# A change to a kernel

A Trainium2 kernel in raw Bass. Each change is traced through the code before it is run; then its result is given, and at the end why.

## The inputs

From the reference program:

~~~python
kernel_name = 'mk_macaron_d2_jaxref_r8_d09a91'
~~~

The reference program's inputs, by name, type and shape:

~~~text
L0_attn_x: float32 [2, 1024, 128]
L0_attn_W_Q: float32 [128, 128]
L0_attn_W_K: float32 [128, 128]
L0_attn_W_V: float32 [128, 128]
L0_attn_W_O: float32 [128, 128]
L0_ffn_Wg: float32 [128, 8]
L0_ffn_W_in: float32 [8, 128, 512]
L0_ffn_W_out: float32 [8, 256, 128]
L1_attn_ln1_g: float32 [128]
L1_attn_ln1_b: float32 [128]
L1_attn_in_W: float32 [128, 256]
L1_attn_in_b: float32 [256]
L1_attn_dw_W: float32 [128, 1, 3]
L1_attn_dw_b: float32 [128]
L1_attn_dt_W: float32 [128, 128]
L1_attn_dt_b: float32 [128]
L1_attn_b_W: float32 [128, 128]
L1_attn_b_b: float32 [128]
L1_attn_c_W: float32 [128, 128]
L1_attn_c_b: float32 [128]
L1_attn_a_log: float32 [128]
L1_attn_d_skip: float32 [128]
L1_attn_out_W: float32 [128, 128]
L1_attn_out_b: float32 [128]
L1_attn_ln2_g: float32 [128]
L1_attn_ln2_b: float32 [128]
L1_attn_f1_W: float32 [128, 256]
L1_attn_f1_b: float32 [256]
L1_attn_f2_W: float32 [256, 128]
L1_attn_f2_b: float32 [128]
L1_ffn_w_ln1: float32 [128]
L1_ffn_Wq: float32 [128, 1024]
L1_ffn_Wkva: float32 [128, 48]
L1_ffn_Wkvb: float32 [16, 512]
L1_ffn_Wo: float32 [1024, 128]
L1_ffn_w_ln2: float32 [128]
L1_ffn_Wgate: float32 [128, 8]
L1_ffn_expert_bias: float32 [8]
L1_ffn_Wg: float32 [8, 128, 64]
L1_ffn_Wu: float32 [8, 128, 64]
L1_ffn_Wd: float32 [8, 64, 128]
L1_ffn_sWg: float32 [1, 128, 64]
L1_ffn_sWu: float32 [1, 128, 64]
L1_ffn_sWd: float32 [1, 64, 128]
~~~

## The kernel

This version passes the check below. Parts that the changes do not touch are left out, as marked.

~~~python
from contextlib import ExitStack
import numpy as np
import concourse.bass as bass
from concourse import mybir
F32 = mybir.dt.float32
F16 = mybir.dt.float16
BF16 = mybir.dt.bfloat16
ALU = mybir.AluOpType
ACT = mybir.ActivationFunctionType
AX = mybir.AxisListType
P = 128
B, S, D = 2, 1024, 128
T = B * S
TT = 512
NT = T // TT
NTT = T // P
H = 16
QUAD = 4
NQ = H // QUAD
NN = B * NQ
KT = S // P
HD0 = D // H
E = 8
F0 = 256
CAP = -(-2 * T * 5 // (E * 4))
ROPE, NOPE, LAT = 32, 32, 16
I1 = 64
EPS = 1e-5
BIG = 1e30
CROW = 96
STEPS = KT * QUAD
SLOPE_PIECES = 3
UNITS = []
# ... lines 34 to 41 left out
def ring_plan(tail, ahead, build):
    plan = []
# ... lines 44 to 47 left out
                 enumerate((h, k) for h in range(2) for k in ("rope", "swap"))]
        plan += [(6 + 6 * h, "lat", h) for h in range(2)]
    if ahead:
        first, last = 5, 26
        plan += [(first + i * (last - first) // len(UNITS), "unit", u) for i, u in enumerate(UNITS)]
        plan.append((28, "turn", 0))
    return [p for _, p in sorted(enumerate(plan), key=lambda e: (e[1][0], e[0]))]
def build_program(nc, a, out):
    with ExitStack() as ctx:
        def sb(name, shape, dt=F32):
            return ctx.enter_context(nc.sbuf_tensor(name, shape, dt))
        def sem(name):
            return ctx.enter_context(nc.semaphore(name))
        XT = sb("XT", [P, T])
        XN = sb("XN", [P, T])
        YA = sb("YA", [P, T])
        QS = sb("QS", [P, H, S], F16)
        KS = sb("KS", [P, H, S], F16)
        PR = sb("PR", [P, 2, QUAD, S])
        VS = sb("VS", [P, KT, QUAD, 32])
        OS = sb("OS", [P, S])
        ON = sb("ON", [P, S])
        RD = sb("RD", [P, KT * QUAD])
        RX = sb("RX", [P, S])
        HL = sb("HL", [P, 4, T], F16)
        WM = sb("WM", [P, 6144])
        QSf = QS[:, :, :].rearrange("p h s -> p (h s)").bitcast(F32)
# ... lines 75 to 78 left out
        at = [0]
# ... lines 80 to 98 left out
        colp = sb("colp", [P, 20])
# ... lines 100 to 105 left out
        identb = sb("identb", [P, P], BF16)
        maskqk = sb("maskqk", [P, P], BF16)
        maskkq = sb("maskkq", [P, P], BF16)
        lower = sb("lower", [P, P], BF16)
        onesb = sb("onesb", [P, P], BF16)
        sel0 = sb("sel0", [P, P])
        sel1 = sb("sel1", [P, P])
        desc = sb("desc", [P, E])
        epsc = sb("epsc", [P, 4])
        BM = sb("BM", [P, 2, QUAD, KT])
        M4 = sb("M4", [P, QUAD * KT])
        CT = sb("CT", [QUAD * KT, P], F16)
        rt = PRf[:, 5120:7680].rearrange("p (n c) -> p n c", n=10)
        ohb = sb("ohb", [P, 256], BF16)
        gT = sb("gT", [P, P])
        def pr_part(o, n):
            return PRf[:, o:o + n]
        NSQ = pr_part(0, 2048).rearrange("p (a t) -> p a t", a=NT)
        NRS = pr_part(2048, 4096).rearrange("p (a b t) -> p a b t", a=NT, b=2)
        GB = pr_part(0, 8192).rearrange("p (a e t) -> p a e t", a=2, e=E)
        HLf = HL[:, :, :].rearrange("p a t -> p (a t)").bitcast(F32)
        GE = HLf[:, 0:1024].rearrange("p (a t) -> p a t", a=2)
        HID = HLf[:, 1024:2560].rearrange("p (a t) -> p a t", a=3)
        XS = HLf[:, 2560:3584].rearrange("p (a t) -> p a t", a=2)
        HGL = HLf[:, 2560:4096].rearrange("p (a t) -> p a t", a=3)
        KH, KL = OS[:, :].bitcast(F16), ON[:, :].bitcast(F16)
        V0 = YA[:, :].rearrange("p (i c) -> p i c", i=NTT)
        VL = sb("VL", [P, NTT, LAT])
        BT = sb("BT", [P, 4, TT])
        XP = QSf[:, 0:2 * (S + 2)].rearrange("p (b s) -> p b s", b=B)
        MX = QSf[:, 2560:2560 + T]
        SG = QSf[:, 5120:5120 + T]
        DTm = KSf[:, 0:T]
        BTm = KSf[:, T:2 * T]
        CTm = KSf[:, 2 * T:3 * T]
        DEC = KSf[:, 3 * T:4 * T]
        ST_ = pr_part(5120, T)
        TMP = BT[:, :, :]
        F1 = OS[:, :].rearrange("p (a t) -> p a t", a=2)
        w_inp = sb("w_inp", [P, 2, P])
        w_dbc = sb("w_dbc", [P, 3, P])
        w_outp = sb("w_outp", [P, P])
        w_f1 = sb("w_f1", [P, 2, P])
        w_f2 = sb("w_f2", [P, 2, P])
        ps = [ctx.enter_context(nc.psum_tensor(f"ps{i}", [P, 2, TT], F32)) for i in range(4)]
        def bank(i):
            return ps[i // 2][:, i % 2, :]
        RING = (4, 5)
        OUTP = ps[3]
        gate_d = [nc.dram_tensor(f"gates{k}", (E, T), F32, kind="Internal").ap() for k in range(4)]
        parts_d = nc.dram_tensor("parts", (B, 4, P, S), F16, kind="Internal").ap()
        s_x0 = sem("s_x0")
        s_w = sem("s_w")
        s_wm = sem("s_wm")
        s_wl = sem("s_wl")
        s_const = sem("s_const")
# ... lines 162 to 165 left out
        s_mean, s_xc, s_sq, s_var = sem("s_mean"), sem("s_xc"), sem("s_sq"), sem("s_var")
        s_rs, s_xn, s_lg, s_va = sem("s_rs"), sem("s_xn"), sem("s_lg"), sem("s_va")
        s_rpe, s_rdv, s_rac = sem("s_rpe"), sem("s_rdv"), sem("s_rac")
        s_gw, s_gb, s_xs = sem("s_gw"), sem("s_gb"), sem("s_xs")
        s_ag, s_ge, s_hid, s_out = sem("s_ag"), sem("s_ge"), sem("s_hid"), sem("s_out")
        s_hg = sem("s_hg")
        s_zero = sem("s_zero")
# ... lines 173 to 190 left out
        s_sp, s_sa, s_sd, s_so = sem("s_sp"), sem("s_sa"), sem("s_sd"), sem("s_so")
# ... lines 192 to 198 left out
            def up(self, ins):
                ins.then_inc(self.s, 1)
                self.n = self.n + 1
            def wait(self):
                self.eng.wait_ge(self.s, self.n)
            def link(self, ins):
                self.up(ins)
                self.wait()
# ... lines 207 to 209 left out
        def tsl(t, n=TT):
            return bass.ds(t * n, n)
        def sp_load(sp):
# ... lines 213 to 227 left out
            for dst, src in ((wqn, a["wqn"]), (wkb, a["wkb"]), (won, a["won"])):
                sp.dma_start(dst, src).then_inc(s_wc, 16)
        N_WFIRST = 16 * 13
        def load_moe_weights(sp):
            sp.dma_start(w_in, a["W_in"].rearrange("e p f -> p e f")).then_inc(s_wm, 16)
            sp.dma_start(w_out, a["W_out"].rearrange("e (c p) o -> p e c o", p=P)).then_inc(s_wm, 16)
        N_CONST = 12
        def pool_const(pool):
            ch = Chain(pool, s_pool)
            for m in (identf, sel0, sel1):
                ch.up(pool.memset(m[:, :], 0.0))
            for m in (identb, maskqk, maskkq):
                ch.up(pool.memset(m[:, :], 0.0))
            ch.up(pool.memset(lower[:, :], 1.0))
            ch.wait()
            for m in (identf, identb):
                pool.affine_select(out=m[:, :], in_=m[:, :], compare_op=ALU.not_equal, fill=1.0, base=0,
                                   pattern=[[-1, P]], channel_multiplier=1).then_inc(s_const, 1)
            pool.affine_select(out=maskqk[:, :], in_=maskqk[:, :], compare_op=ALU.is_ge, fill=-BIG, base=0,
                               pattern=[[-1, P]], channel_multiplier=1).then_inc(s_const, 1)
            pool.affine_select(out=maskkq[:, :], in_=maskkq[:, :], compare_op=ALU.is_ge, fill=-BIG, base=0,
                               pattern=[[1, P]], channel_multiplier=-1).then_inc(s_const, 1)
            pool.affine_select(out=lower[:, :], in_=lower[:, :], compare_op=ALU.is_gt, fill=0.0, base=0,
                               pattern=[[1, P]], channel_multiplier=-1).then_inc(s_const, 1)
            for m, r in ((sel0, HD0), (sel1, LAT)):
                pool.affine_select(out=m[:, :].rearrange("p (j c) -> p j c", j=QUAD),
                                   in_=m[:, :].rearrange("p (j c) -> p j c", j=QUAD),
                                   compare_op=ALU.not_equal, fill=1.0, base=-r,
                                   pattern=[[-32, QUAD], [0, 32]], channel_multiplier=1).then_inc(s_const, 1)
            pool.memset(onesb[:, :], 1.0).then_inc(s_const, 1)
            pool.memset(mean_w[:, :], 1.0 / D).then_inc(s_const, 1)
            pool.memset(ones1[:, :], 1.0).then_inc(s_const, 1)
            pool.memset(BM[:, :, :, :], -3e38).then_inc(s_const, 1)
            for e in range(E):
                ins = pool.memset(desc[:, e:e + 1], float(E - e))
            pool.memset(epsc[:, 0:1], EPS)
            ins = pool.memset(epsc[:, 1:2], EPS * EPS)
            ins.then_inc(s_const, 1)
# ... lines 266 to 277 left out
        def norm_src(mode):
            return YA if mode in ("rms", "ln2") else XT
# ... lines 280 to 314 left out
        def act_norm(act, k, mode, ch):
# ... lines 316 to 325 left out
            for t in range(NT):
                act.wait_ge(s_va, 4 * k + t + 1)
                if n == 2:
                    ch.wait()
                act.activation(NRS[:, t, 0:n, :], NRS[:, t, 0:n, :], ACT.Exp, scale=-0.5).then_inc(s_rs, 1)
        def pe_router(pe, r, kn, w, bias, cap):
            pe.wait_ge(s_xn, 4 * (kn + 1))
            for i in range(NTT):
                o = bank(0)[:, i * E:(i + 1) * E]
                ins = pe.matmul(o, XN[:, i * P:(i + 1) * P], w, start=True, stop=not bias)
                if bias:
                    ins = pe.matmul(o, ones1[0:1, :], brow[0:1, :], start=False, stop=True)
            ins.then_inc(s_rpe, 1)
            if cap:
                pe.wait_ge(s_rdv, 3 * r + 2)
                pe.matmul(bank(1)[:, 0:256], lower[:, :], ohb[:, :], start=True, stop=True)
                pe.matmul(bank(2)[:, 0:256], onesb[:, :], ohb[:, :], start=True, stop=True).then_inc(s_rpe, 1)
            pe.wait_ge(s_rdv, 3 * r + 3)
            ins = pe.transpose(bank(3)[:, 0:P], rt[:, 0, 0:P], identf[:, :])
            ins.then_inc(s_rpe, 1 if cap else 2)
        def act_router(act, r):
            act.wait_ge(s_rdv, 3 * r + 1)
            act.activation(rt[:, 1, 0:P], rt[:, 0, 0:P], ACT.Exp).then_inc(s_rac, 1)
        def dve_router(dve, r, cap, ch):
            def v3(i, o=0):
                return rt[:, i, o:o + P].rearrange("p (i e) -> p i e", e=E)
            def over_e(x):
                return x.unsqueeze(2).to_broadcast([P, NTT, E])
            m = [rt[:, 9, 16 * q:16 * q + 16] for q in range(8)]
            dve.wait_ge(s_rpe, 3 * r + 1)
            lg = bank(0)[:, 0:P].rearrange("p (i e) -> p i e", e=E)
            ch.link(dve.tensor_reduce(m[0], lg, AX.X, ALU.max))
            dve.tensor_tensor(v3(0), lg, over_e(m[0]), ALU.subtract).then_inc(s_rdv, 1)
            dve.wait_ge(s_rac, r + 1)
            ch.link(dve.tensor_reduce(m[1], v3(1), AX.X, ALU.add))
            ch.link(dve.reciprocal(m[2], m[1]))
            ch.link(dve.tensor_tensor(v3(2), v3(1), over_e(m[2]), ALU.mult))
            def best(p, w, oh):
                ch.link(dve.tensor_reduce(m[3], p, AX.X, ALU.max))
                ch.link(dve.tensor_tensor(w, p, over_e(m[3]), ALU.is_equal))
                ch.link(dve.tensor_tensor(w, w, desc[:, :].unsqueeze(1).to_broadcast([P, NTT, E]), ALU.mult))
                ch.link(dve.tensor_reduce(m[4], w, AX.X, ALU.max))
                ch.link(dve.tensor_tensor(oh, w, over_e(m[4]), ALU.is_equal))
            best(v3(2), v3(3), v3(4, 0))
            ch.link(dve.scalar_tensor_tensor(out=v3(5), in0=v3(4, 0), scalar=-2.0, in1=v3(2),
                                             op0=ALU.mult, op1=ALU.add))
            best(v3(5), v3(3), v3(4, P))
            oh = rt[:, 4, :]
            if cap:
                dve.tensor_copy(ohb[:, :], oh).then_inc(s_rdv, 1)
                dve.wait_ge(s_rpe, 3 * r + 2)
                ch.link(dve.tensor_copy(rt[:, 5, :], bank(2)[:, 0:256]))
                src = 5
                for step, dst in ((8, 6), (16, 7), (32, 6), (64, 7), (128, 6)):
                    ch.up(dve.tensor_copy(rt[:, dst, 0:step], rt[:, src, 0:step]))
                    ch.link(dve.tensor_tensor(rt[:, dst, step:256], rt[:, src, step:256],
                                              rt[:, src, 0:256 - step], ALU.add))
                    src = dst
                ch.link(dve.tensor_tensor(rt[:, 7, :], rt[:, 6, :], rt[:, 5, :], ALU.subtract))
                ch.link(dve.tensor_tensor(rt[:, 7, :], rt[:, 7, :], bank(1)[:, 0:256], ALU.add))
                ch.link(dve.scalar_tensor_tensor(out=rt[:, 8, :], in0=rt[:, 7, :], scalar=float(CAP), in1=oh,
                                                 op0=ALU.is_lt, op1=ALU.mult))
                kept = rt[:, 8, :]
            else:
                ch.up(dve.tensor_copy(rt[:, 8, 0:8], oh[:, 0:8]))
                dve.tensor_copy(ohb[:, 0:8], oh[:, 0:8]).then_inc(s_rdv, 1)
                kept = oh
            ch.wait()
            ch.link(dve.tensor_tensor(rt[:, 5, 0:P], kept[:, 0:P], kept[:, P:256], ALU.add))
            ch.link(dve.tensor_tensor(v3(5), v3(5), v3(2), ALU.mult))
            ch.link(dve.tensor_reduce(m[5], v3(5), AX.X, ALU.add))
            if cap:
                ch.link(dve.tensor_scalar(m[5], m[5], 1e-9, None, ALU.max))
            ch.link(dve.reciprocal(m[6], m[5]))
            dve.tensor_tensor(rt[:, 0, 0:P].rearrange("p (e i) -> p i e", e=E), v3(5), over_e(m[6]),
                              ALU.mult).then_inc(s_rdv, 1)
            dve.wait_ge(s_rpe, 3 * r + 3)
            dve.tensor_copy(gT[:, :], bank(3)[:, 0:P]).then_inc(s_hg, 1)
        def sp_gates(sp, r, halves):
            sp.wait_ge(s_hg, r + 1)
            sp.dma_start(gate_d[r].rearrange("e (i t) -> (e i) t", t=P), gT[:, :]).then_inc(s_gw, 16)
            sp.wait_ge(s_gw, 16 * (r + 1))
            for t in range(NT):
                if t >= 2:
                    sp.wait_ge(s_xs, 4 * r + t - 1)
                if halves:
                    for h in range(2):
                        src = gate_d[r].rearrange("(g h) t -> h g t", h=2)[h:h + 1, :, t * TT:(t + 1) * TT]
                        sp.dma_start(GB[64 * h:64 * h + 64, t % 2, 0:4, :],
                                     src.to_broadcast([64, 4, TT])).then_inc(s_gb, 16)
                else:
                    src = gate_d[r].unsqueeze(0)[:, :, t * TT:(t + 1) * TT]
                    sp.dma_start(GB[:, t % 2, :, :], src.to_broadcast([P, E, TT])).then_inc(s_gb, 32)
                sp.wait_ge(s_gb, 32 * (4 * r + t + 1))
        ST0 = 2 * E
        ST1 = 5
        def ag_base(r):
            return (0, NT * ST0, 2 * NT * ST0, 2 * NT * ST0 + NT * ST1)[r]
        def pairbank(u, g):
            return bank(2 + 2 * (u % 3) + g)
        XSB = (0, NT * E, 2 * NT * E, 2 * NT * E)
        s_xg = sem("s_xg")
        def pool_moe0(pool, r):
            for t in range(NT):
                pool.wait_ge(s_gb, 32 * (4 * r + t + 1))
                for e in range(E):
                    n = t * E + e
                    if n >= 2:
                        pool.wait_ge(s_ag, ag_base(r) + 2 * (n - 1))
                    ins = pool.tensor_tensor(XS[:, n % 2, :], XN[:, tsl(t)], GB[:, t % 2, e, :], ALU.mult)
                    ins.then_inc(s_xg, 1)
                    if r == 0 and E <= n < E + H:
                        if n == E:
                            pool.wait_ge(s_compd, 2)
                        pool.memset(QS[:, n - E, :].bitcast(F32), 0.0).then_inc(s_zero, 1)
                pool.wait_ge(s_xg, XSB[r] + (t + 1) * E)
                pool.memset(epsc[:, 3:4], 0.0).then_inc(s_xs, 1)
# ... lines 443 to 486 left out
        def rows1(g):
            return P if g < 4 else I1
# ... lines 489 to 519 left out
        def hgl_base(r):
            return (r - 2) * NT * ST1
# ... lines 522 to 538 left out
        def pool_moe1(pool, r):
            base = ag_base(r)
            for u in range(NT * ST1):
                t, g = u // ST1, u % ST1
                n = rows1(g)
                if g == 0:
                    pool.wait_ge(s_gb, 32 * (4 * r + t + 1))
                pool.wait_ge(s_hgl, hgl_base(r) + u + 1)
                if u >= 3:
                    pool.wait_ge(s_out, base + u - 2)
                if g < 4:
                    pool.tensor_tensor(HID[:, u % 3, :], HGL[:, u % 3, :], GB[:, t % 2, g, :],
                                       ALU.mult).then_inc(s_hid, 1)
                else:
                    pool.tensor_copy(HID[0:n, u % 3, :], HGL[0:n, u % 3, :]).then_inc(s_hid, 1)
                if g == 4:
                    pool.wait_ge(s_hid, base + u + 1)
                    pool.memset(epsc[:, 3:4], 0.0).then_inc(s_xs, 1)
# ... lines 557 to 561 left out
        def quad_builds(m):
            return [(kind, m, h) for h in range(2) for kind in ("rope", "swap", "lat")]
        PROLOGUE = ([("qk", w, 2 * b_ + t) for b_ in range(B) for w in range(2) for t in range(2)]
# ... lines 565 to 571 left out
        TAIL = [("den", 0)] + [("spread", h) for h in range(2)] + [("proj", h) for h in range(2)]
# ... lines 573 to 602 left out
        STK = (6 * 16, 4 * 16)
# ... lines 604 to 879 left out
        KDMA = 16 * 6
        ZERO = (2 * H + 3, 2 * H + 3 + 3, 2 * H + 3 + 6)
        def pool_attn_setup(pool, k):
            if k:
                pool.wait_ge(s_xup, setup_after[k])
                pool.memset(KS[:, B:2 * B, :].rearrange("p h s -> p (h s)").bitcast(F32), 0.0).then_inc(s_zero, 1)
                pool.wait_ge(s_zero, ZERO[k] - 2)
                pool.memset(KS[CROW:CROW + 1, 0:B, :].rearrange("p h s -> p (h s)"), -1.0).then_inc(s_zero, 1)
                pool.wait_ge(s_zero, ZERO[k] - 1)
                pool.memset(VS[:, :, :, LAT:LAT + 1].rearrange("p a j c -> p (a j) c"), 1.0).then_inc(s_zero, 1)
                pool.wait_ge(s_zero, ZERO[k])
                return
            for h in range(H):
                pool.memset(KS[:, h, :].bitcast(F32), 0.0).then_inc(s_zero, 1)
            pool.memset(VS[:, :, :, :].rearrange("p a j c -> p (a j c)"), 0.0).then_inc(s_zero, 1)
            pool.wait_ge(s_zero, H + 1)
            pool.memset(KS[CROW:CROW + 1, :, :].rearrange("p h s -> p (h s)"), -1.0).then_inc(s_zero, 1)
            pool.wait_ge(s_zero, H + 2)
            pool.memset(VS[:, :, :, HD0:HD0 + 1].rearrange("p a j c -> p (a j) c"), 1.0).then_inc(s_zero, 1)
# ... lines 899 to 1079 left out
        N_WL = 16 * 10
# ... lines 1081 to 1092 left out
            act.copy(w_lat[:, :, :].rearrange("p g m -> p (g m)"), bank(6)).then_inc(s_compd, 1)
            act.wait_ge(s_comp, 2)
            act.copy(wo1[:, :, :].rearrange("p g m -> p (g m)"), bank(7)).then_inc(s_compd, 1)
        def pe_scan(pe, kn):
            for t in range(NT):
                if t == 0:
                    pe.wait_ge(s_xn, 4 * (kn + 1))
                else:
                    pe.wait_ge(s_sa, 2 * t)
                pe.matmul(bank(0), w_inp[:, 0, :], XN[:, tsl(t)], start=True, stop=True)
                pe.matmul(bank(1), w_inp[:, 1, :], XN[:, tsl(t)], start=True, stop=True).then_inc(s_sp, 1)
            for t in range(NT):
                pe.wait_ge(s_sd, 1 + t // 2)
                if t:
                    pe.wait_ge(s_so, t)
                for w in range(3):
                    ins = pe.matmul(bank(2 + w), w_dbc[:, w, :], MX[:, tsl(t)], start=True, stop=True)
                ins.then_inc(s_sp, 1)
            for t in range(NT):
                pe.wait_ge(s_sd, 3 + t // 2)
                if t >= 2:
                    pe.wait_ge(s_ya, 4 + t - 1)
                pe.matmul(bank(5 + t % 2), w_outp[:, :], DTm[:, tsl(t)], start=True, stop=True).then_inc(s_sp, 1)
        def act_scan(act, ch):
            for t in range(NT):
                b_, o = divmod(t * TT, S)
                act.wait_ge(s_sp, t + 1)
                act.activation(XP[:, b_, 1 + o:1 + o + TT], bank(0), ACT.Identity,
                               bias=colp[:, C_INB0:C_INB0 + 1]).then_inc(s_sa, 1)
                act.activation(SG[:, tsl(t)], bank(1), ACT.Sigmoid, bias=colp[:, C_INB1:C_INB1 + 1]).then_inc(s_sa, 1)
            ch.link(act.activation(colw[:, 2:3], colp[:, C_A:C_A + 1], ACT.Exp))
            ch.link(act.mul(colw[:, 3:4], colw[:, 2:3], -1.0))
            for t in range(NT):
                act.wait_ge(s_sp, NT + t + 1)
                ch.up(act.activation(BTm[:, tsl(t)], bank(3), ACT.Tanh, bias=colp[:, C_BB:C_BB + 1]))
                ch.up(act.activation(CTm[:, tsl(t)], bank(4), ACT.Tanh, bias=colp[:, C_CB:C_CB + 1]))
                ch.link(act.activation(DEC[:, tsl(t)], bank(2), ACT.Abs, bias=colp[:, C_DTB:C_DTB + 1]))
                ch.link(act.activation(DEC[:, tsl(t)], DEC[:, tsl(t)], ACT.Exp, scale=-1.0))
                act.activation(DEC[:, tsl(t)], DEC[:, tsl(t)], ACT.Ln, bias=1.0).then_inc(s_sa, 1)
            for t in range(NT):
                act.wait_ge(s_so, t + 1)
                act.activation(DEC[:, tsl(t)], DTm[:, tsl(t)], ACT.Exp, scale=colw[:, 3:4]).then_inc(s_sa, 1)
        def dve_scan(dve, kn, ch):
            def col(c):
                return colp[:, c:c + 1]
            dve.wait_ge(s_xn, 4 * (kn + 1))
            for b_ in range(B):
                ch.up(dve.memset(XP[:, b_, 0:1], 0.0))
                ch.up(dve.memset(XP[:, b_, S + 1:S + 2], 0.0))
            for b_ in range(B):
                dve.wait_ge(s_sa, 4 * (b_ + 1))
                ch.wait()
                m = MX[:, b_ * S:(b_ + 1) * S]
                ch.link(dve.tensor_scalar(m, XP[:, b_, 1:S + 1], col(C_DW1), col(C_DWB), ALU.mult, ALU.add))
                ch.link(dve.scalar_tensor_tensor(out=m, in0=XP[:, b_, 0:S], scalar=col(C_DW0), in1=m,
                                                 op0=ALU.mult, op1=ALU.add))
                dve.scalar_tensor_tensor(out=m, in0=XP[:, b_, 2:S + 2], scalar=col(C_DW2), in1=m,
                                         op0=ALU.mult, op1=ALU.add).then_inc(s_sd, 1)
            for t in range(NT):
                dve.wait_ge(s_sa, 2 * NT + t + 1)
                ch.link(dve.tensor_scalar(DTm[:, tsl(t)], bank(2), col(C_DTB), 0.0, ALU.add, ALU.max))
                dve.tensor_tensor(DTm[:, tsl(t)], DTm[:, tsl(t)], DEC[:, tsl(t)], ALU.add).then_inc(s_so, 1)
            for b_ in range(B):
                c = slice(b_ * S, (b_ + 1) * S)
                dve.wait_ge(s_sa, 3 * NT + 2 * (b_ + 1))
                dve.wait_ge(s_so, NT)
                ch.link(dve.tensor_tensor(BTm[:, c], BTm[:, c], DTm[:, c], ALU.mult))
                ch.link(dve.tensor_tensor(BTm[:, c], BTm[:, c], MX[:, c], ALU.mult))
                ch.link(dve.tensor_tensor_scan(ST_[:, c], DEC[:, c], BTm[:, c], 0.0, ALU.mult, ALU.add))
                ch.link(dve.tensor_tensor(ST_[:, c], ST_[:, c], CTm[:, c], ALU.mult))
                ch.link(dve.scalar_tensor_tensor(out=ST_[:, c], in0=MX[:, c], scalar=col(C_DSK), in1=ST_[:, c],
                                                 op0=ALU.mult, op1=ALU.add))
                dve.tensor_tensor(DTm[:, c], ST_[:, c], SG[:, c], ALU.mult).then_inc(s_sd, 1)
            for t in range(NT):
                dve.wait_ge(s_sp, 2 * NT + t + 1)
                dve.scalar_tensor_tensor(out=YA[:, tsl(t)], in0=bank(5 + t % 2), scalar=col(C_OB),
                                         in1=YA[:, tsl(t)], op0=ALU.add, op1=ALU.add).then_inc(s_ya, 1)
        def pe_ffn(pe, kn):
            pe.wait_ge(s_xn, 4 * (kn + 1))
            for t in range(NT):
                if t:
                    pe.wait_ge(s_sa, 4 * NT + 2 * t)
                pe.matmul(bank(0), w_f1[:, 0, :], XN[:, tsl(t)], start=True, stop=True)
                pe.matmul(bank(1), w_f1[:, 1, :], XN[:, tsl(t)], start=True, stop=True).then_inc(s_sp, 1)
                pe.wait_ge(s_sa, 4 * NT + 2 * (t + 1))
                if t >= 2:
                    pe.wait_ge(s_xup, xup_base["scan", 0] + t - 1)
                pe.matmul(bank(2 + t % 2), w_f2[:, 0, :], F1[:, 0, :], start=True, stop=False)
                pe.matmul(bank(2 + t % 2), w_f2[:, 1, :], F1[:, 1, :], start=False, stop=True).then_inc(s_sp, 1)
        def act_ffn(act):
            for t in range(NT):
                act.wait_ge(s_sp, 3 * NT + 2 * t + 1)
                for c in range(2):
                    act.activation(F1[:, c, :], bank(c), ACT.Gelu,
                                   bias=colp[:, C_F1B0 + c:C_F1B0 + c + 1]).then_inc(s_sa, 1)
        def dve_ffn(dve, ch):
            for t in range(NT):
                dve.wait_ge(s_sp, 3 * NT + 2 * (t + 1))
                ch.link(dve.scalar_tensor_tensor(out=YA[:, tsl(t)], in0=bank(2 + t % 2),
                                                 scalar=colp[:, C_F2B:C_F2B + 1], in1=YA[:, tsl(t)],
                                                 op0=ALU.add, op1=ALU.add))
                dve.tensor_tensor(XT[:, tsl(t)], XT[:, tsl(t)], YA[:, tsl(t)], ALU.add).then_inc(s_xup, 1)
        def pe_store(pe):
            pe.wait_ge(s_xup, xup_base["end", 0])
            for i in range(NTT):
                ins = pe.transpose(bank(i // 4)[:, (i % 4) * P:(i % 4 + 1) * P], XT[:, i * P:(i + 1) * P], identf[:, :])
# ... lines 1199 to 1215 left out
        def _(sp):
            sp_load(sp)
            sp_gates(sp, 0, False)
            sp_attn(sp, 0)
            sp.wait_ge(s_xup, 12)
            sp_gates(sp, 1, False)
            sp_last_weights(sp)
            sp_attn(sp, 1)
            sp_gates(sp, 2, True)
            sp_attn(sp, 2)
            sp_gates(sp, 3, True)
            sp_store(sp)
        @block.gpsimd
        def _(pool):
            pool_const(pool)
            ch = Chain(pool, s_pool)
            ch.n = 7
            pool_attn_setup(pool, 0)
            pool_moe0(pool, 0)
            pool_attn(pool, 0, ch)
            pool_moe0(pool, 1)
            pool_attn_setup(pool, 1)
            pool_attn(pool, 1, ch)
            pool_moe1(pool, 2)
            pool_attn_setup(pool, 2)
            pool_attn(pool, 2, ch)
            pool_moe1(pool, 3)
        @block.scalar
        def _(act):
            ch = Chain(act, s_act)
            act.wait_ge(s_const, N_CONST)
            act_norm(act, 0, "plain", ch)
            act_router(act, 0)
            act_comp(act)
            act_moe0(act, 0)
            act_norm(act, 1, "plain", ch)
            act_attn(act, 0)
            act_norm(act, 2, "plain", ch)
            act_router(act, 1)
            act_moe0(act, 1)
            act_norm(act, 3, "fused", ch)
            act_attn(act, 1)
            act_norm(act, 4, "rms", ch)
            act_router(act, 2)
            act_moe1(act, 2)
            act_norm(act, 5, "fused", ch)
            act_scan(act, ch)
            act_norm(act, 6, "ln2", ch)
            act_ffn(act)
            act_norm(act, 7, "fused", ch)
            act_attn(act, 2)
            act_norm(act, 8, "rms", ch)
            act_router(act, 3)
            act_moe1(act, 3)
# ... lines 1270 to 1300 left out
        def _(dve):
            ch = Chain(dve, s_dve)
            dve_load(dve)
            dve.wait_ge(s_const, N_CONST)
            dve.wait_ge(s_w, N_WFIRST)
            dve_norm(dve, 0, "plain")
            dve_router(dve, 0, True, ch)
            dve_moe0(dve, 0)
            dve_norm(dve, 1, "plain")
            dve_attn(dve, 0, ch)
            dve_norm(dve, 2, "plain")
            dve_router(dve, 1, True, ch)
            dve_moe0(dve, 1)
            dve_norm(dve, 3, "fused", w=colw[:, 0:1])
            dve_attn(dve, 1, ch)
            dve_norm(dve, 4, "rms", w=colw[:, 1:2])
            dve_router(dve, 2, False, ch)
            dve_moe1(dve, 2, ch)
            dve_norm(dve, 5, "fused", w=colp[:, C_L1G:C_L1G + 1], b=colp[:, C_L1B:C_L1B + 1], ch=ch)
            dve_scan(dve, 5, ch)
            dve_norm(dve, 6, "ln2", w=colp[:, C_L2G:C_L2G + 1], b=colp[:, C_L2B:C_L2B + 1], ch=ch)
            dve_ffn(dve, ch)
            dve_norm(dve, 7, "fused", w=colw[:, 0:1])
            dve_attn(dve, 2, ch)
            dve_norm(dve, 8, "rms", w=colw[:, 1:2])
            dve_router(dve, 3, False, ch)
            dve_moe1(dve, 3, ch)
            dve_store(dve)
def shape_constants():
# ... lines 1330 to 1344 left out
    return {"slopes": slope_rows, "kpos": kpos, "cosT": np.tile(c32, (4, 1)), "sinT": np.tile(s32, (4, 1))}
# ... lines 1346 to 1381 left out
def kernel(**inputs):
# ... lines 1383 to 1386 left out
    aps = {k: nc.dram_tensor(k, v.shape, mybir.dt.from_np(v.dtype), kind="ExternalInput").ap()
           for k, v in arrays.items()}
    out = nc.dram_tensor("out", (T, D), F32, kind="ExternalOutput").ap()
# ... lines 1390 to 1393 left out
~~~

## The check

Each version is built for the chip and then run in the instruction-level simulator with its race detector on. The run must end, and the outputs must be finite and agree with the reference within bounds. A version can fail by a data race, a semaphore race, a deadlock, NaN or inf, wrong values, a read of memory that it has not written, or a refusal by the build. The simulator fills memory that was never written with NaN and refuses most reads of bytes that still belong to an earlier tile.

## Change 1, to the kernel above

~~~diff
--- before.py
+++ after.py
@@ -48,9 +48,13 @@
                  enumerate((h, k) for h in range(2) for k in ("rope", "swap"))]
         plan += [(6 + 6 * h, "lat", h) for h in range(2)]
     if ahead:
-        first, last = 5, 26
-        plan += [(first + i * (last - first) // len(UNITS), "unit", u) for i, u in enumerate(UNITS)]
-        plan.append((28, "turn", 0))
+        first, last = 4, 24
+        spans = [KT - s // QUAD + 2 for s in range(first, last + 1)]
+        for i, u in enumerate(UNITS):
+            at = sum(spans) * i / len(UNITS)
+            step = next(s for s in range(len(spans)) if sum(spans[:s + 1]) > at)
+            plan.append((first + step, "unit", u))
+        plan.append((26, "turn", 0))
     return [p for _, p in sorted(enumerate(plan), key=lambda e: (e[1][0], e[0]))]
 def build_program(nc, a, out):
     with ExitStack() as ctx:
@@ -106,7 +110,8 @@
         identb = sb("identb", [P, P], BF16)
         maskqk = sb("maskqk", [P, P], BF16)
         maskkq = sb("maskkq", [P, P], BF16)
-        lower = sb("lower", [P, P], BF16)
+        lessall = sb("lessall", [P, P], BF16)
+        goon = sb("goon", [P, 256])
         onesb = sb("onesb", [P, P], BF16)
         sel0 = sb("sel0", [P, P])
         sel1 = sb("sel1", [P, P])
@@ -141,7 +146,7 @@
         DEC = KSf[:, 3 * T:4 * T]
         ST_ = pr_part(5120, T)
         TMP = BT[:, :, :]
-        F1 = OS[:, :].rearrange("p (a t) -> p a t", a=2)
+        F1 = QSf[:, 0:2048].rearrange("p (a c t) -> p a c t", a=2, c=2)
         w_inp = sb("w_inp", [P, 2, P])
         w_dbc = sb("w_dbc", [P, 3, P])
         w_outp = sb("w_outp", [P, P])
@@ -152,7 +157,7 @@
             return ps[i // 2][:, i % 2, :]
         RING = (4, 5)
         OUTP = ps[3]
-        gate_d = [nc.dram_tensor(f"gates{k}", (E, T), F32, kind="Internal").ap() for k in range(4)]
+        gate_d = nc.dram_tensor("gates", (4, E, T), F32, kind="Internal").ap()
         parts_d = nc.dram_tensor("parts", (B, 4, P, S), F16, kind="Internal").ap()
         s_x0 = sem("s_x0")
         s_w = sem("s_w")
@@ -166,7 +171,8 @@
         s_mean, s_xc, s_sq, s_var = sem("s_mean"), sem("s_xc"), sem("s_sq"), sem("s_var")
         s_rs, s_xn, s_lg, s_va = sem("s_rs"), sem("s_xn"), sem("s_lg"), sem("s_va")
         s_rpe, s_rdv, s_rac = sem("s_rpe"), sem("s_rdv"), sem("s_rac")
-        s_gw, s_gb, s_xs = sem("s_gw"), sem("s_gb"), sem("s_xs")
+        s_gw, s_xs = sem("s_gw"), sem("s_xs")
+        s_gb = [sem(f"s_gb{g}") for g in range(4)]
         s_ag, s_ge, s_hid, s_out = sem("s_ag"), sem("s_ge"), sem("s_hid"), sem("s_out")
         s_hg = sem("s_hg")
         s_zero = sem("s_zero")
@@ -231,14 +237,15 @@
         def load_moe_weights(sp):
             sp.dma_start(w_in, a["W_in"].rearrange("e p f -> p e f")).then_inc(s_wm, 16)
             sp.dma_start(w_out, a["W_out"].rearrange("e (c p) o -> p e c o", p=P)).then_inc(s_wm, 16)
-        N_CONST = 12
+        N_CONST = 13
         def pool_const(pool):
             ch = Chain(pool, s_pool)
             for m in (identf, sel0, sel1):
                 ch.up(pool.memset(m[:, :], 0.0))
             for m in (identb, maskqk, maskkq):
                 ch.up(pool.memset(m[:, :], 0.0))
-            ch.up(pool.memset(lower[:, :], 1.0))
+            ch.up(pool.memset(lessall[:, :], -1.0))
+            ch.up(pool.memset(goon[:, :], 1.0))
             ch.wait()
             for m in (identf, identb):
                 pool.affine_select(out=m[:, :], in_=m[:, :], compare_op=ALU.not_equal, fill=1.0, base=0,
@@ -247,8 +254,9 @@
                                pattern=[[-1, P]], channel_multiplier=1).then_inc(s_const, 1)
             pool.affine_select(out=maskkq[:, :], in_=maskkq[:, :], compare_op=ALU.is_ge, fill=-BIG, base=0,
                                pattern=[[1, P]], channel_multiplier=-1).then_inc(s_const, 1)
-            pool.affine_select(out=lower[:, :], in_=lower[:, :], compare_op=ALU.is_gt, fill=0.0, base=0,
-                               pattern=[[1, P]], channel_multiplier=-1).then_inc(s_const, 1)
+            pool.affine_select(out=lessall[:, :], in_=lessall[:, :], compare_op=ALU.is_ge, fill=0.0, base=0,
+                               pattern=[[-1, P]], channel_multiplier=1).then_inc(s_const, 1)
+            pool.memset(goon[:, :].rearrange("p (e b) -> p e b", e=E)[:, :, 0:1], 0.0).then_inc(s_const, 1)
             for m, r in ((sel0, HD0), (sel1, LAT)):
                 pool.affine_select(out=m[:, :].rearrange("p (j c) -> p j c", j=QUAD),
                                    in_=m[:, :].rearrange("p (j c) -> p j c", j=QUAD),
@@ -329,8 +337,9 @@
                     ch.wait()
                 act.activation(NRS[:, t, 0:n, :], NRS[:, t, 0:n, :], ACT.Exp, scale=-0.5).then_inc(s_rs, 1)
         def pe_router(pe, r, kn, w, bias, cap):
-            pe.wait_ge(s_xn, 4 * (kn + 1))
             for i in range(NTT):
+                if i % 4 == 0:
+                    pe.wait_ge(s_xn, 4 * kn + i // 4 + 1)
                 o = bank(0)[:, i * E:(i + 1) * E]
                 ins = pe.matmul(o, XN[:, i * P:(i + 1) * P], w, start=True, stop=not bias)
                 if bias:
@@ -338,7 +347,7 @@
             ins.then_inc(s_rpe, 1)
             if cap:
                 pe.wait_ge(s_rdv, 3 * r + 2)
-                pe.matmul(bank(1)[:, 0:256], lower[:, :], ohb[:, :], start=True, stop=True)
+                pe.matmul(bank(1)[:, 0:256], lessall[:, :], ohb[:, :], start=True, stop=True)
                 pe.matmul(bank(2)[:, 0:256], onesb[:, :], ohb[:, :], start=True, stop=True).then_inc(s_rpe, 1)
             pe.wait_ge(s_rdv, 3 * r + 3)
             ins = pe.transpose(bank(3)[:, 0:P], rt[:, 0, 0:P], identf[:, :])
@@ -352,50 +361,48 @@
             def over_e(x):
                 return x.unsqueeze(2).to_broadcast([P, NTT, E])
             m = [rt[:, 9, 16 * q:16 * q + 16] for q in range(8)]
+            first = desc[:, :].unsqueeze(1).to_broadcast([P, NTT, E])
             dve.wait_ge(s_rpe, 3 * r + 1)
             lg = bank(0)[:, 0:P].rearrange("p (i e) -> p i e", e=E)
             ch.link(dve.tensor_reduce(m[0], lg, AX.X, ALU.max))
             dve.tensor_tensor(v3(0), lg, over_e(m[0]), ALU.subtract).then_inc(s_rdv, 1)
-            dve.wait_ge(s_rac, r + 1)
-            ch.link(dve.tensor_reduce(m[1], v3(1), AX.X, ALU.add))
-            ch.link(dve.reciprocal(m[2], m[1]))
-            ch.link(dve.tensor_tensor(v3(2), v3(1), over_e(m[2]), ALU.mult))
-            def best(p, w, oh):
-                ch.link(dve.tensor_reduce(m[3], p, AX.X, ALU.max))
-                ch.link(dve.tensor_tensor(w, p, over_e(m[3]), ALU.is_equal))
-                ch.link(dve.tensor_tensor(w, w, desc[:, :].unsqueeze(1).to_broadcast([P, NTT, E]), ALU.mult))
-                ch.link(dve.tensor_reduce(m[4], w, AX.X, ALU.max))
-                ch.link(dve.tensor_tensor(oh, w, over_e(m[4]), ALU.is_equal))
-            best(v3(2), v3(3), v3(4, 0))
-            ch.link(dve.scalar_tensor_tensor(out=v3(5), in0=v3(4, 0), scalar=-2.0, in1=v3(2),
+            dve.wait_ge(s_rdv, 3 * r + 1)
+            ch.link(dve.scalar_tensor_tensor(out=v3(3), in0=v3(0), scalar=0.0, in1=first,
+                                             op0=ALU.is_equal, op1=ALU.mult))
+            ch.link(dve.tensor_reduce(m[4], v3(3), AX.X, ALU.max))
+            ch.link(dve.tensor_tensor(v3(4, 0), v3(3), over_e(m[4]), ALU.is_equal))
+            ch.link(dve.scalar_tensor_tensor(out=v3(5), in0=v3(4, 0), scalar=-BIG, in1=v3(0),
                                              op0=ALU.mult, op1=ALU.add))
-            best(v3(5), v3(3), v3(4, P))
+            ch.link(dve.tensor_reduce(m[3], v3(5), AX.X, ALU.max))
+            ch.link(dve.tensor_tensor(v3(3), v3(5), over_e(m[3]), ALU.is_equal))
+            ch.link(dve.tensor_tensor(v3(3), v3(3), first, ALU.mult))
+            ch.link(dve.tensor_reduce(m[4], v3(3), AX.X, ALU.max))
+            ch.link(dve.tensor_tensor(v3(4, P), v3(3), over_e(m[4]), ALU.is_equal))
             oh = rt[:, 4, :]
             if cap:
-                dve.tensor_copy(ohb[:, :], oh).then_inc(s_rdv, 1)
+                def by_e(x):
+                    return x.rearrange("p (b e) -> p e b", e=E)
+                def eb(x):
+                    return x.rearrange("p (e b) -> p e b", e=E)
+                dve.tensor_copy(eb(ohb[:, :]), by_e(oh)).then_inc(s_rdv, 1)
+                dve.wait_ge(s_rac, r + 1)
+                ch.up(dve.tensor_reduce(m[1], v3(1), AX.X, ALU.add))
                 dve.wait_ge(s_rpe, 3 * r + 2)
-                ch.link(dve.tensor_copy(rt[:, 5, :], bank(2)[:, 0:256]))
-                src = 5
-                for step, dst in ((8, 6), (16, 7), (32, 6), (64, 7), (128, 6)):
-                    ch.up(dve.tensor_copy(rt[:, dst, 0:step], rt[:, src, 0:step]))
-                    ch.link(dve.tensor_tensor(rt[:, dst, step:256], rt[:, src, step:256],
-                                              rt[:, src, 0:256 - step], ALU.add))
-                    src = dst
-                ch.link(dve.tensor_tensor(rt[:, 7, :], rt[:, 6, :], rt[:, 5, :], ALU.subtract))
-                ch.link(dve.tensor_tensor(rt[:, 7, :], rt[:, 7, :], bank(1)[:, 0:256], ALU.add))
-                ch.link(dve.scalar_tensor_tensor(out=rt[:, 8, :], in0=rt[:, 7, :], scalar=float(CAP), in1=oh,
-                                                 op0=ALU.is_lt, op1=ALU.mult))
+                ch.link(dve.tensor_tensor_scan(rt[:, 6, :], goon[:, :], bank(2)[:, 0:256], 0.0, ALU.mult, ALU.add))
+                ch.link(dve.tensor_tensor(rt[:, 7, :], rt[:, 6, :], bank(1)[:, 0:256], ALU.add))
+                ch.link(dve.scalar_tensor_tensor(out=by_e(rt[:, 8, :]), in0=eb(rt[:, 7, :]), scalar=float(CAP),
+                                                 in1=by_e(oh), op0=ALU.is_lt, op1=ALU.mult))
                 kept = rt[:, 8, :]
             else:
-                ch.up(dve.tensor_copy(rt[:, 8, 0:8], oh[:, 0:8]))
-                dve.tensor_copy(ohb[:, 0:8], oh[:, 0:8]).then_inc(s_rdv, 1)
+                dve.memset(ohb[:, 0:8], 0.0).then_inc(s_rdv, 1)
+                dve.wait_ge(s_rac, r + 1)
                 kept = oh
-            ch.wait()
             ch.link(dve.tensor_tensor(rt[:, 5, 0:P], kept[:, 0:P], kept[:, P:256], ALU.add))
-            ch.link(dve.tensor_tensor(v3(5), v3(5), v3(2), ALU.mult))
+            ch.link(dve.tensor_tensor(v3(5), v3(5), v3(1), ALU.mult))
             ch.link(dve.tensor_reduce(m[5], v3(5), AX.X, ALU.add))
             if cap:
-                ch.link(dve.tensor_scalar(m[5], m[5], 1e-9, None, ALU.max))
+                ch.link(dve.scalar_tensor_tensor(out=m[5], in0=m[1], scalar=1e-9, in1=m[5],
+                                                 op0=ALU.mult, op1=ALU.max))
             ch.link(dve.reciprocal(m[6], m[5]))
             dve.tensor_tensor(rt[:, 0, 0:P].rearrange("p (e i) -> p i e", e=E), v3(5), over_e(m[6]),
                               ALU.mult).then_inc(s_rdv, 1)
@@ -408,15 +415,18 @@
             for t in range(NT):
                 if t >= 2:
                     sp.wait_ge(s_xs, 4 * r + t - 1)
-                if halves:
-                    for h in range(2):
-                        src = gate_d[r].rearrange("(g h) t -> h g t", h=2)[h:h + 1, :, t * TT:(t + 1) * TT]
-                        sp.dma_start(GB[64 * h:64 * h + 64, t % 2, 0:4, :],
-                                     src.to_broadcast([64, 4, TT])).then_inc(s_gb, 16)
-                else:
-                    src = gate_d[r].unsqueeze(0)[:, :, t * TT:(t + 1) * TT]
-                    sp.dma_start(GB[:, t % 2, :, :], src.to_broadcast([P, E, TT])).then_inc(s_gb, 32)
-                sp.wait_ge(s_gb, 32 * (4 * r + t + 1))
+                for g in range(4):
+                    if halves:
+                        for h in range(2):
+                            src = gate_d[r, 2 * g + h:2 * g + h + 1, t * TT:(t + 1) * TT]
+                            sp.dma_start(GB[64 * h:64 * h + 64, t % 2, g, :],
+                                         src.to_broadcast([64, TT])).then_inc(s_gb[g], 16)
+                    else:
+                        src = gate_d[r, 2 * g:2 * g + 2, t * TT:(t + 1) * TT].unsqueeze(0)
+                        sp.dma_start(GB[:, t % 2, 2 * g:2 * g + 2, :],
+                                     src.to_broadcast([P, 2, TT])).then_inc(s_gb[g], 32)
+                for g in range(4):
+                    sp.wait_ge(s_gb[g], 32 * (4 * r + t + 1))
         ST0 = 2 * E
         ST1 = 5
         def ag_base(r):
@@ -427,8 +437,9 @@
         s_xg = sem("s_xg")
         def pool_moe0(pool, r):
             for t in range(NT):
-                pool.wait_ge(s_gb, 32 * (4 * r + t + 1))
                 for e in range(E):
+                    if e % 2 == 0:
+                        pool.wait_ge(s_gb[e // 2], 32 * (4 * r + t + 1))
                     n = t * E + e
                     if n >= 2:
                         pool.wait_ge(s_ag, ag_base(r) + 2 * (n - 1))
@@ -541,8 +552,8 @@
             for u in range(NT * ST1):
                 t, g = u // ST1, u % ST1
                 n = rows1(g)
-                if g == 0:
-                    pool.wait_ge(s_gb, 32 * (4 * r + t + 1))
+                if g < 4:
+                    pool.wait_ge(s_gb[g], 32 * (4 * r + t + 1))
                 pool.wait_ge(s_hgl, hgl_base(r) + u + 1)
                 if u >= 3:
                     pool.wait_ge(s_out, base + u - 2)
@@ -1093,20 +1104,28 @@
             act.copy(w_lat[:, :, :].rearrange("p g m -> p (g m)"), bank(6)).then_inc(s_compd, 1)
             act.wait_ge(s_comp, 2)
             act.copy(wo1[:, :, :].rearrange("p g m -> p (g m)"), bank(7)).then_inc(s_compd, 1)
+        A_ABS, A_LN, A_DEC, A_FFN = 2 * NT, 3 * NT, 4 * NT, 5 * NT
+        s_sg = sem("s_sg")
+        def dbc_bank(t, w):
+            return bank(2 + 3 * (t % 2) + w)
         def pe_scan(pe, kn):
             for t in range(NT):
+                pe.wait_ge(s_xn, 4 * kn + t + 1)
+                if t >= 2:
+                    pe.wait_ge(s_sa, 2 * (t - 1))
                 if t == 0:
                     pe.wait_ge(s_xn, 4 * (kn + 1))
-                else:
-                    pe.wait_ge(s_sa, 2 * t)
-                pe.matmul(bank(0), w_inp[:, 0, :], XN[:, tsl(t)], start=True, stop=True)
-                pe.matmul(bank(1), w_inp[:, 1, :], XN[:, tsl(t)], start=True, stop=True).then_inc(s_sp, 1)
+                pe.matmul(bank(2 * (t % 2)), w_inp[:, 0, :], XN[:, tsl(t)], start=True, stop=True)
+                pe.matmul(bank(2 * (t % 2) + 1), w_inp[:, 1, :], XN[:, tsl(t)], start=True,
+                          stop=True).then_inc(s_sp, 1)
+            pe.wait_ge(s_sa, A_ABS)
             for t in range(NT):
                 pe.wait_ge(s_sd, 1 + t // 2)
-                if t:
-                    pe.wait_ge(s_so, t)
+                if t >= 2:
+                    pe.wait_ge(s_sa, A_ABS + t - 1)
+                    pe.wait_ge(s_so, t - 1)
                 for w in range(3):
-                    ins = pe.matmul(bank(2 + w), w_dbc[:, w, :], MX[:, tsl(t)], start=True, stop=True)
+                    ins = pe.matmul(dbc_bank(t, w), w_dbc[:, w, :], MX[:, tsl(t)], start=True, stop=True)
                 ins.then_inc(s_sp, 1)
             for t in range(NT):
                 pe.wait_ge(s_sd, 3 + t // 2)
@@ -1117,21 +1136,34 @@
             for t in range(NT):
                 b_, o = divmod(t * TT, S)
                 act.wait_ge(s_sp, t + 1)
-                act.activation(XP[:, b_, 1 + o:1 + o + TT], bank(0), ACT.Identity,
+                act.activation(XP[:, b_, 1 + o:1 + o + TT], bank(2 * (t % 2)), ACT.Identity,
                                bias=colp[:, C_INB0:C_INB0 + 1]).then_inc(s_sa, 1)
-                act.activation(SG[:, tsl(t)], bank(1), ACT.Sigmoid, bias=colp[:, C_INB1:C_INB1 + 1]).then_inc(s_sa, 1)
+                act.activation(SG[:, tsl(t)], bank(2 * (t % 2) + 1), ACT.Sigmoid,
+                               bias=colp[:, C_INB1:C_INB1 + 1]).then_inc(s_sa, 1)
             ch.link(act.activation(colw[:, 2:3], colp[:, C_A:C_A + 1], ACT.Exp))
             ch.link(act.mul(colw[:, 3:4], colw[:, 2:3], -1.0))
             for t in range(NT):
                 act.wait_ge(s_sp, NT + t + 1)
-                ch.up(act.activation(BTm[:, tsl(t)], bank(3), ACT.Tanh, bias=colp[:, C_BB:C_BB + 1]))
-                ch.up(act.activation(CTm[:, tsl(t)], bank(4), ACT.Tanh, bias=colp[:, C_CB:C_CB + 1]))
-                ch.link(act.activation(DEC[:, tsl(t)], bank(2), ACT.Abs, bias=colp[:, C_DTB:C_DTB + 1]))
-                ch.link(act.activation(DEC[:, tsl(t)], DEC[:, tsl(t)], ACT.Exp, scale=-1.0))
+                act.activation(BTm[:, tsl(t)], dbc_bank(t, 1), ACT.Tanh, bias=colp[:, C_BB:C_BB + 1])
+                act.activation(CTm[:, tsl(t)], dbc_bank(t, 2), ACT.Tanh, bias=colp[:, C_CB:C_CB + 1])
+                act.activation(DEC[:, tsl(t)], dbc_bank(t, 0), ACT.Abs,
+                               bias=colp[:, C_DTB:C_DTB + 1]).then_inc(s_sa, 1)
+                act.wait_ge(s_sa, A_ABS + t + 1)
+                ch.up(act.activation(DEC[:, tsl(t)], DEC[:, tsl(t)], ACT.Exp, scale=-1.0))
+            ch.wait()
+            for t in range(NT):
                 act.activation(DEC[:, tsl(t)], DEC[:, tsl(t)], ACT.Ln, bias=1.0).then_inc(s_sa, 1)
             for t in range(NT):
-                act.wait_ge(s_so, t + 1)
+                act.wait_ge(s_so, NT + t + 1)
                 act.activation(DEC[:, tsl(t)], DTm[:, tsl(t)], ACT.Exp, scale=colw[:, 3:4]).then_inc(s_sa, 1)
+        def pool_scan(pool):
+            for t in range(NT):
+                if t % 2 == 0:
+                    pool.wait_ge(s_sd, 1 + t // 2)
+                pool.wait_ge(s_sa, A_ABS + t + 1)
+                pool.tensor_tensor(BTm[:, tsl(t)], BTm[:, tsl(t)], MX[:, tsl(t)], ALU.mult)
+                pool.tensor_tensor(CTm[:, tsl(t)], CTm[:, tsl(t)], SG[:, tsl(t)], ALU.mult).then_inc(s_sg, 1)
+                pool.tensor_tensor(SG[:, tsl(t)], MX[:, tsl(t)], SG[:, tsl(t)], ALU.mult).then_inc(s_sg, 1)
         def dve_scan(dve, kn, ch):
             def col(c):
                 return colp[:, c:c + 1]
@@ -1149,45 +1181,58 @@
                 dve.scalar_tensor_tensor(out=m, in0=XP[:, b_, 2:S + 2], scalar=col(C_DW2), in1=m,
                                          op0=ALU.mult, op1=ALU.add).then_inc(s_sd, 1)
             for t in range(NT):
-                dve.wait_ge(s_sa, 2 * NT + t + 1)
-                ch.link(dve.tensor_scalar(DTm[:, tsl(t)], bank(2), col(C_DTB), 0.0, ALU.add, ALU.max))
+                dve.wait_ge(s_sp, NT + t + 1)
+                dve.tensor_scalar(DTm[:, tsl(t)], dbc_bank(t, 0), col(C_DTB), 0.0, ALU.add,
+                                  ALU.max).then_inc(s_so, 1)
+            dve.wait_ge(s_so, NT)
+            for t in range(NT):
+                dve.wait_ge(s_sa, A_LN + t + 1)
                 dve.tensor_tensor(DTm[:, tsl(t)], DTm[:, tsl(t)], DEC[:, tsl(t)], ALU.add).then_inc(s_so, 1)
+            dve.wait_ge(s_so, 2 * NT)
             for b_ in range(B):
                 c = slice(b_ * S, (b_ + 1) * S)
-                dve.wait_ge(s_sa, 3 * NT + 2 * (b_ + 1))
-                dve.wait_ge(s_so, NT)
+                dve.wait_ge(s_sg, 4 * (b_ + 1))
                 ch.link(dve.tensor_tensor(BTm[:, c], BTm[:, c], DTm[:, c], ALU.mult))
-                ch.link(dve.tensor_tensor(BTm[:, c], BTm[:, c], MX[:, c], ALU.mult))
+                dve.wait_ge(s_sa, A_DEC + 2 * (b_ + 1))
                 ch.link(dve.tensor_tensor_scan(ST_[:, c], DEC[:, c], BTm[:, c], 0.0, ALU.mult, ALU.add))
                 ch.link(dve.tensor_tensor(ST_[:, c], ST_[:, c], CTm[:, c], ALU.mult))
-                ch.link(dve.scalar_tensor_tensor(out=ST_[:, c], in0=MX[:, c], scalar=col(C_DSK), in1=ST_[:, c],
-                                                 op0=ALU.mult, op1=ALU.add))
-                dve.tensor_tensor(DTm[:, c], ST_[:, c], SG[:, c], ALU.mult).then_inc(s_sd, 1)
+                dve.scalar_tensor_tensor(out=DTm[:, c], in0=SG[:, c], scalar=col(C_DSK), in1=ST_[:, c],
+                                         op0=ALU.mult, op1=ALU.add).then_inc(s_sd, 1)
             for t in range(NT):
                 dve.wait_ge(s_sp, 2 * NT + t + 1)
                 dve.scalar_tensor_tensor(out=YA[:, tsl(t)], in0=bank(5 + t % 2), scalar=col(C_OB),
                                          in1=YA[:, tsl(t)], op0=ALU.add, op1=ALU.add).then_inc(s_ya, 1)
         def pe_ffn(pe, kn):
-            pe.wait_ge(s_xn, 4 * (kn + 1))
-            for t in range(NT):
-                if t:
-                    pe.wait_ge(s_sa, 4 * NT + 2 * t)
-                pe.matmul(bank(0), w_f1[:, 0, :], XN[:, tsl(t)], start=True, stop=True)
-                pe.matmul(bank(1), w_f1[:, 1, :], XN[:, tsl(t)], start=True, stop=True).then_inc(s_sp, 1)
-                pe.wait_ge(s_sa, 4 * NT + 2 * (t + 1))
+            def down(t):
+                pe.wait_ge(s_sa, A_FFN + 2 * (t + 1))
                 if t >= 2:
                     pe.wait_ge(s_xup, xup_base["scan", 0] + t - 1)
-                pe.matmul(bank(2 + t % 2), w_f2[:, 0, :], F1[:, 0, :], start=True, stop=False)
-                pe.matmul(bank(2 + t % 2), w_f2[:, 1, :], F1[:, 1, :], start=False, stop=True).then_inc(s_sp, 1)
+                for c in range(2):
+                    ins = pe.matmul(bank(2 + t % 2), w_f2[:, c, :], F1[:, t % 2, c, :], start=(c == 0), stop=(c == 1))
+                ins.then_inc(s_sp, 1)
+            pe.wait_ge(s_xn, 4 * (kn + 1))
+            for t in range(NT):
+                if t >= 2:
+                    pe.wait_ge(s_sa, A_FFN + 2 * (t - 1))
+                for c in range(2):
+                    ins = pe.matmul(bank(4 * (t % 2) + c), w_f1[:, c, :], XN[:, tsl(t)], start=True, stop=True)
+                ins.then_inc(s_sp, 1)
+                if t:
+                    down(t - 1)
+            down(NT - 1)
+        def out_count(t):
+            return 3 * NT + (2 * t + 3 if t < NT - 1 else 2 * NT)
         def act_ffn(act):
             for t in range(NT):
-                act.wait_ge(s_sp, 3 * NT + 2 * t + 1)
+                act.wait_ge(s_sp, 3 * NT + 1 if t == 0 else 3 * NT + 2 * t)
+                if t >= 2:
+                    act.wait_ge(s_sp, out_count(t - 2))
                 for c in range(2):
-                    act.activation(F1[:, c, :], bank(c), ACT.Gelu,
+                    act.activation(F1[:, t % 2, c, :], bank(4 * (t % 2) + c), ACT.Gelu,
                                    bias=colp[:, C_F1B0 + c:C_F1B0 + c + 1]).then_inc(s_sa, 1)
         def dve_ffn(dve, ch):
             for t in range(NT):
-                dve.wait_ge(s_sp, 3 * NT + 2 * (t + 1))
+                dve.wait_ge(s_sp, out_count(t))
                 ch.link(dve.scalar_tensor_tensor(out=YA[:, tsl(t)], in0=bank(2 + t % 2),
                                                  scalar=colp[:, C_F2B:C_F2B + 1], in1=YA[:, tsl(t)],
                                                  op0=ALU.add, op1=ALU.add))
@@ -1229,7 +1274,7 @@
         def _(pool):
             pool_const(pool)
             ch = Chain(pool, s_pool)
-            ch.n = 7
+            ch.n = 8
             pool_attn_setup(pool, 0)
             pool_moe0(pool, 0)
             pool_attn(pool, 0, ch)
@@ -1237,6 +1282,7 @@
             pool_attn_setup(pool, 1)
             pool_attn(pool, 1, ch)
             pool_moe1(pool, 2)
+            pool_scan(pool)
             pool_attn_setup(pool, 2)
             pool_attn(pool, 2, ch)
             pool_moe1(pool, 3)
~~~

### Trace

1. Inventory, in diff order.
 - `ring_plan`: units spread over steps 4..24, turn at 26.
 - `lower` becomes `lessall`; new `goon` [P,256].
 - `F1` moves from `OS` to `QSf[:,0:2048]` with two slots.
 - `gate_d` becomes one DRAM tensor; `s_gb` becomes four semaphores.
 - `pool_const`: extra memsets, `N_CONST` 13, `ch.n` 8.
 - `pe_router`: per-slab `s_xn` waits. `dve_router`: top-2 from logits, one scan for ranks.
 - `sp_gates`, `pool_moe0`, `pool_moe1`: per-group gate loads and waits.
 - Scan: banks 0..3 and 2..7, new `pool_scan`, `s_sg`, renumbered `s_sa` and `s_so`.
 - FFN: two-deep pipeline on banks 0,1 / 4,5 and 2,3.

2. `ring_plan`. With KT=8 and QUAD=4, `spans` runs from 9 (s=4) to 4 (s=24). `at` stays below the sum, so `next` always finds a step. Steps never decrease, and all units precede turn 26. The consumers of the plan (pe_ring, dve_ring, ring_starts) are left out, so nothing more can be claimed.

3. Constants. Chain ups: 3 + 3 + `lessall` + `goon` = 8, equal to `ch.n = 8`. `s_const`: 2 identities, 2 masks, `lessall`, `goon`, 2 sels, `onesb`, `mean_w`, `ones1`, `BM`, final = 13. The second `goon` memset follows `ch.wait()`. `goon` adds 1 KiB; part of the allocation is left out, so no sum is formed.

4. Does the new rank equal the old one? `lessall[k,m]` is -1 where k-m >= 0. Bank 1 then holds minus the block's count of tokens k>=m. Bank 2 holds block totals, laid out `(e b)` with b = 0..31, first choices before second. The scan computes `goon*state + total` and resets where b=0, which gives the inclusive sum. Adding bank 1 leaves earlier blocks plus k<m, the old exclusive rank. Values are small integers, exact in fp32. The scan takes one PSUM input, and the later add also takes one, within VectorE's limit of one PSUM tensor.

5. Top-2 arithmetic. `v3(0)` is logit minus max, exactly 0 at the maximum, so `is_equal 0.0` then `mult first` selects the lowest index. The second pick adds -1e30 to the first. Gates use unnormalised `v3(1)`; the floor becomes `m[1]*1e-9`, which cancels against the removed division. `m[1]` is written in the cap branch, the only one that reads it. Every read of `v3(1)` follows `wait_ge(s_rac, r+1)`. In the non-cap branch `oh` is already linked, so the removed `ch.wait()` leaves nothing open. `s_rdv` still moves by 3 per router.

6. `pe_router` writes bank 0 once slab 0 of `XN` is ready. Could norm work still read bank 0? The printed `act_norm` tail writes `NRS` in place from SBUF; the earlier reads and their banks are left out. No printed line shows a collision, so this stays a residual risk.

7. Gates. Group g covers experts 2g and 2g+1; in halves mode e = 2g+h, as before. Each group adds 32 per t in either mode, and SP waits for all four at `32*(4r+t+1)`. t=2 reuses slot 0 only after `s_xs` >= 4r+1. Pool waits for group e//2, or g<4, before reading `GB`; g=4 does not read it. `rt` lies under `GB`, but the loads follow `s_hg`, which follows the last `rt` use.

8. Scan counts. `s_sa`: 8 for XP/SG, Abs 9..12, Ln 13..16, decay 17..20, matching bases 8, 12, 16, 20. `s_so`: ReLU 1..4, add 5..8; ACT waits NT+t+1, so DEC is overwritten only after DVE read it. In-projection t=2 reuses banks 0,1 after `s_sa` >= 2, t=3 banks 2,3 after 4. `dbc` starts after `s_sa` >= 8; t=2 reuses banks 2..4 after `s_sa` >= 9 and `s_so` >= 1. Output banks 5,6 follow `s_sd` >= 3, which follows `s_sa` >= 18, hence all Abs reads.

9. ACT Abs and DVE `tensor_scalar` both read `dbc_bank(t, 0)` after the same `s_sp` >= NT+t+1. Formerly DVE waited on `s_sa`. Is this a race? The bytes are only read, so no value changes by order. The Trainium skill's PSUM page warns that simultaneous ACT and DVE reads of one bank and quadrant collide on hardware. ACT first runs two 512-column Tanh reads on banks (t,1) and (t,2), while DVE starts bank (t,0) at once if free. At t=0, DVE's 512 columns should finish near 0.7 us, before Abs begins at over 0.9 us. For t=1 both may lag PE, but ACT still has two Tanh passes plus Exp per trip and falls behind DVE. Nothing orders them, though; this is the weakest place if the detector counts read pairs.

10. `pool_scan`. `MX` follows `s_sd` 1 at t=0 and 2 at t=2. Pool's use of `BTm`, `CTm` follows Abs, which follows both Tanh writes on ACT's strict FIFO, `s_sa` >= 9+t. Pool forms B·MX, C·SG, then MX·SG. The last overwrites `SG`, which the preceding instruction reads, with no wait between the two. `s_sg` gives 2 per t; DVE waits 4 for b=0 and 8 for b=1. The result is scan·C·SG + DSK·MX·SG, the old formula. The final `DTm` write follows `s_sa` >= 18 or 20, after ACT read those tiles. Pool reaches this after `pool_moe1(2)`, and DVE's first `s_sd` needs no Pool work after that, so there is no cycle.

11. FFN. `s_sp` from 12: up0 13, up1 14, down0 15, up2 16, down1 17, up3 18, down2 19, down3 20. ACT waits 13, 14, 16, 18; `out_count` gives 15, 17, 19, 20. `F1` slot 0 at t=2 waits 15, after down0 read it. Up t=2 waits `s_sa` >= 22, both Gelus of t=0. Down t=2 reuses bank 2 after the first `s_xup`. `F1` overlays `XP`, whose last read precedes the norm that FFN waits for. It lies inside QS words the scan had already dirtied.

12. Weighing. Counts, banks, slots and formulas agree in every printed hunk. The riskiest new access is the shared ACT/DVE read of `dbc_bank(t, 0)`: its writer is ordered by `wait_ge(s_sp, NT + t + 1)` and its reuse by the `s_sa` and `s_so` waits; only the read pair stays unordered. The expected result is a pass, with a bank conflict as the main alternative.

Verdict before the run: it passes the check (chance of passing: 66 in 100).

### Result

The version failed with a data race.

~~~text
PsumBankConflict: PSUM bank conflict (core 0): Activation READ(ps1) and the earlier DVE READ(ps1) both use PSUM bank 2, partitions 0-31, and nothing orders them: the earlier instruction is DVE instruction #1174 and engine Activation is only synchronized with DVE instructions through #1170.
Prior Instruction I-12899 : DVE TensorScalarPtr wait:S[s_sp]>=5 out=[dt.float32@KS_set:[[8192, 128], [1, 512]]] in=[dt.float32@ps1_set:[[1024, 128], [1, 512]], dt.float32@colp_set+8:[[20, 128], [1, 1]], 0] op0=AluOpType.add reverse0=False op1=AluOpType.max reverse1=False apply_transpose=False is_tensor_scalar_addr=False is_scalar_tensor_tensor=False is_tensor_tensor_scan=False negate_second_output=False  update:S[s_so]++1
Current Instruction I-2906 : ACT Activation out=[dt.float32@KS_set+6144:[[8192, 128], [1, 512]]] in=[dt.float32@ps1_set:[[1024, 128], [1, 512]], dt.float32@colp_set+8:[[20, 128], [1, 1]], 1, 0] func=ActivationFunctionType.Abs  update:S[s_sa]++1
~~~

## Trying a fix

Step 9 found it: DVE #1174, waiting `s_sp` >= 5, reads bank 2 at t=0, and ACT's Abs reads it while synchronized with DVE only through #1170. A repair must order the pair; ACT waiting for `s_so` >= t+1 keeps both Tanh reads free and DVE's early start.

~~~diff
--- before.py
+++ after.py
@@ -1147,4 +1147,5 @@
                 act.activation(BTm[:, tsl(t)], dbc_bank(t, 1), ACT.Tanh, bias=colp[:, C_BB:C_BB + 1])
                 act.activation(CTm[:, tsl(t)], dbc_bank(t, 2), ACT.Tanh, bias=colp[:, C_CB:C_CB + 1])
+                act.wait_ge(s_so, t + 1)
                 act.activation(DEC[:, tsl(t)], dbc_bank(t, 0), ACT.Abs,
                                bias=colp[:, C_DTB:C_DTB + 1]).then_inc(s_sa, 1)
~~~

Each Abs now follows the ReLU read that raises `s_so` to t+1, in all four trips. No count changes. DVE needs only `s_sp` there, and PE's reuse for t=2 needs Abs 0 and ReLU 0, so no cycle appears. The rest of the scan, the Pool products and the new FFN slots may still hide a fault, likely where `F1` in `QSf` meets left-out attention setup. A pass is more probable than not. Chance of passing: 77 in 100.

The patched version passed the check.

The run confirms that `act.wait_ge(s_so, t + 1)` before Abs removes the conflict in all four trips, and the feared fault around `F1`, a guess at left-out lines, did not show; the patched version was not run on a chip. The patch cures the fault. It gives up the freedom of Abs, and of what stands behind it on ACT, the next trip's Tanh reads included, to start before or beside the ReLU. The line `pe.wait_ge(s_so, t - 1)` is now implied by PE's `s_sa` wait.

## Why change 1 failed

The deciding rule is in the message and in the Trainium skill's PSUM page: two different engines on one bank and quadrant must be ordered, two reads included. Before the change, `dve.wait_ge(s_sa, 2 * NT + t + 1)` put the ReLU after ACT's whole trip, Abs included.

By that page an overlap on trn2 raises `PSUM_COLLISION`, status 1004, and mostly gives wrong read data. Whether the two reads would overlap in time was not run.

The trace in hindsight. Step 9 found the exact pair and said "Nothing orders them, though", but let estimated durations, "near 0.7 us" against "over 0.9 us", outweigh that. Durations give no order, and the estimate assumed that DVE starts at once. At t=0 that assumption is unsupported: `dve_scan` first finishes the convolution for `b_ = 1`, while PE's first `dbc` matmuls, and so ACT's trip, need only `s_sd` >= 1 from DVE. The PSUM page lists ScalarE-read with VectorE-read as a collision, and the check runs with a race detector, so the doubt "if the detector counts read pairs" was no ground for forecasting a pass.

"The bytes are only read, so no value changes by order" holds for either order of the two reads, but it does not cover an overlap. Step 12 says correctly that the writer and the reuse are ordered and that only the read pair is not, but it repeats the error by still forecasting a pass.

Step 8's counts stand, and the patched version passed with them unchanged. They order PE's reuse of the bank and say nothing about the two readers.

To carry over. When a change replaces a VectorE wait on ScalarE with a wait on their common TensorE producer, check every PSUM bank that both engines read: reads of one bank and quadrant by two engines need an order made by semaphores, direct or through another engine, and estimated durations do not supply one.
